# Running eight steps of the second pass as interleaved 64-row matmuls on the two row halves of the PE array

A Trainium2 kernel in raw Bass, reviewed for correctness before it was run.

## The reference

~~~python
import numpy as np
import jax
import jax.numpy as jnp
def _softmax(x, axis=-1):
    return jax.nn.softmax(x, axis=axis)
def _gelu(x):
    return jax.nn.gelu(x, approximate=True)
def _silu(x):
    return jax.nn.silu(x)
def _sigmoid(x):
    return jax.nn.sigmoid(x)
def _layernorm(x, axis=-1, eps=1e-05):
    m = jnp.mean(x, axis=axis, keepdims=True)
    v = jnp.var(x, axis=axis, keepdims=True)
    return (x - m) / jnp.sqrt(v + eps)
def _scatter_add(tgt, idx, src, axis=0):
    return tgt.at[idx].add(src)
def _segment_sum(src, seg, n):
    return jax.ops.segment_sum(src, seg, n)
kernel_name = 'mk_rec_standalone_d1_rec_r8_2b2dd8'
def setup_inputs(seed: int=0):
    np.random.seed(seed)
    _w = jnp.asarray
    def _rec_inputs():
        import jax
        import jax.numpy as jnp
        _rk = jax.random.key(seed)
        r_features = jax.random.uniform(jax.random.fold_in(_rk, 1), (1024, 2, 5128), jnp.float32, 0.0, 1)
        r_stm = 0.00782532 + 1.00527 * jax.random.normal(jax.random.fold_in(_rk, 2), (1024, 2, 1), jnp.float32)
        return (r_features, r_stm)
    r_features, r_stm = _rec_inputs()
    def _L0_rec_setup():
        import jax, jax.numpy as jnp
        import numpy as np
        B, P, NUM_FEATURES, M = (512, 2, 5128, 512)
        key = jax.random.key(seed)
        ks = jax.random.split(key, 8)
        return {'features': jax.random.uniform(ks[0], (B, P, NUM_FEATURES), dtype=jnp.float32), 'stm': jax.random.normal(ks[1], (B, P, 1), dtype=jnp.float32), 'W_ft': jax.random.normal(ks[2], (M, NUM_FEATURES), dtype=jnp.float32) * 0.01, 'b_ft': jax.random.normal(ks[3], (M,), dtype=jnp.float32) * 0.01, 'W1': jax.random.normal(ks[4], (32, 2 * M), dtype=jnp.float32) * 0.05, 'b1': jax.random.normal(ks[5], (32,), dtype=jnp.float32) * 0.05, 'W2': jax.random.normal(ks[6], (1, 32), dtype=jnp.float32) * 0.1, 'b2': jax.random.normal(ks[7], (1,), dtype=jnp.float32) * 0.1}
    _L0_rec_all = _L0_rec_setup()
    _L0_rec_in = {k: v for k, v in _L0_rec_all.items() if k in ('W_ft', 'b_ft', 'W1', 'b1', 'W2', 'b2')}
    del _L0_rec_all
    return {'r_features': r_features, 'r_stm': r_stm, 'L0_rec_W_ft': _L0_rec_in['W_ft'], 'L0_rec_b_ft': _L0_rec_in['b_ft'], 'L0_rec_W1': _L0_rec_in['W1'], 'L0_rec_b1': _L0_rec_in['b1'], 'L0_rec_W2': _L0_rec_in['W2'], 'L0_rec_b2': _L0_rec_in['b2']}
def reference(r_features, r_stm, L0_rec_W_ft, L0_rec_b_ft, L0_rec_W1, L0_rec_b1, L0_rec_W2, L0_rec_b2):
    import jax
    import jax.numpy as jnp
    def _L0_rec_ref(features, stm, W_ft, b_ft, W1, b1, W2, b2):
        import jax, jax.numpy as jnp
        import numpy as np
        B, P, NUM_FEATURES, M = (512, 2, 5128, 512)
        w = jnp.einsum('bpf,mf->bpm', features, W_ft) + b_ft
        accumulator = stm * w
        l1_x = jnp.clip(accumulator, 0.0, 1.0).reshape(features.shape[0], -1)
        l2_x = jnp.clip(l1_x @ W1.T + b1, 0.0, 1.0)
        return l2_x @ W2.T + b2
    y = _L0_rec_ref(r_features, r_stm, L0_rec_W_ft, L0_rec_b_ft, L0_rec_W1, L0_rec_b1, L0_rec_W2, L0_rec_b2)
    return y
_drawn_inputs = setup_inputs
def setup_inputs(seed=0):
    import zlib
    import numpy as np
    out = dict(_drawn_inputs(seed))
    spreads = {}
    factors = {'L0_rec_b_ft': 2.797}
    for name, (base, spread) in spreads.items():
        noise = np.random.default_rng([zlib.crc32(name.encode()), seed]).standard_normal(out[name].shape)
        drawn = base * np.exp(spread * noise) if base else spread * noise
        out[name] = jnp.asarray(drawn.astype(out[name].dtype))
    for name, factor in factors.items():
        out[name] = (out[name] * factor).astype(out[name].dtype)
    return out
~~~

## The kernel before

This version passed the check below.

~~~python
from contextlib import ExitStack
import concourse.bass as bass
from concourse import mybir
F32 = mybir.dt.float32
F32R = mybir.dt.float32r
ALU = mybir.AluOpType
ACT = mybir.ActivationFunctionType
P = 128
BANK = 512
HALF = 256
WARM_UP = 22
K_PAIRS = 20
COLS = 1024
MH = 256
PASSES = 3
STEPS = PASSES * K_PAIRS + K_PAIRS // 2
STAGED = 4
OPEN = 12
RAW = 6
RAW_HOME = 4
HI = 3
OPEN_HALVES = ((0, 0), (1, 0), (2, 0), (0, 1), (3, 0), (1, 1), (2, 1), (3, 1)) + tuple(
    (g, pos) for g in range(STAGED, OPEN) for pos in range(2))
TURN = 2 * K_PAIRS
LATE_S2 = STAGED
CLOSING = ((0, 0, 0, BANK), (1, 1, 0, BANK), (2, 2, 0, BANK), (3, 3, 0, HALF), (3, 4, HALF, BANK))
HALVES = (((0, 0, 0), (1, 1, 4)), ((1, 1, 0), (0, 0, 4)), ((1, 0, 0), (0, 1, 4)), ((0, 0, 0), (1, 1, 0)))
def pass_of(g):
    f = min(g // K_PAIRS, PASSES)
    return f, g - f * K_PAIRS
def feature_net(nc, x_p, w_p, x_rest, w_rest, stm, b_ft, w1_t, b1, w2_t, b2, out):
    L1 = w1_t.shape[2]
    Q = P // L1
    QB = BANK // Q
    M = 2 * MH
    UT = M // P
    PERSP = COLS // BANK
    KT1 = PERSP * UT
    R = 8
    ctx = ExitStack()
    with ctx:
        base = (nc.sbuf_base + 63) // 64 * 64
        place = [base]
        def sb(name, shape, dt=F32, at=None):
            nbytes = 4
            for n in shape[1:]:
                nbytes *= n
            offset = place[0] if at is None else at
            if at is None:
                place[0] += (nbytes + 63) // 64 * 64
            return nc.alloc_sbuf_tensor_at(name, shape, dt, offset=offset)
        def sem(name):
            return ctx.enter_context(nc.semaphore(name))
        CST = 2 * RAW_HOME
        TST = CST + 4
        KEPT = 2 * RAW
        OUT = TST + 8
        xs_at = place[0]
        xs = sb("xs", [P, TST + K_PAIRS, COLS])
        x_lo = [sb("x_lo_home", [P, CST, COLS], F32R, at=xs_at),
                sb("x_lo_early", [P, 4, COLS], F32R, at=xs_at + 4 * CST * COLS),
                sb("x_lo_late", [P, 4, COLS], F32R, at=xs_at + 4 * TST * COLS)]
        ws_at = place[0]
        ws = sb("ws", [P, KEPT + K_PAIRS, MH])
        w_lo = sb("w_lo", [P, RAW, 2, MH], F32R, at=ws_at)
        x_hi = sb("x_hi", [P, HI, 2, COLS], F32R)
        w_hi = sb("w_hi", [P, HI, 2, MH], F32R)
        c_at = place[0]
        c_early = sb("c_early", [P, 2, 2 * COLS])
        c_late = sb("c_late", [P, 2, 2 * COLS], at=xs_at + 4 * CST * COLS)
        c_all = [c_early[:, 0, :], c_early[:, 1, :], c_late[:, 0, :], c_late[:, 1, :]]
        open_x = sb("open_x", [P, STAGED, COLS], at=c_at)
        xr_raw = sb("xr_raw", [P, 2, COLS], at=c_at)
        wr_raw = sb("wr_raw", [P, 2, MH], at=c_at + 8 * COLS)
        xr_low = sb("xr_low", [P, 2, COLS], F32R, at=c_at)
        wr_low = sb("wr_low", [P, 2, MH], F32R, at=c_at + 8 * COLS)
        xr_at = place[0]
        xr = sb("xr", [P, 2, COLS], F32R)
        open_w = sb("open_w", [P, STAGED, MH], at=xr_at)
        wr = sb("wr", [P, 2, MH], F32R)
        stm_at = xs_at + 4 * (TST + 4) * COLS
        stm_all = sb("stm_all", [P, 2, COLS], at=stm_at)
        hid = sb("hid", [P, 2, QB], at=stm_at + 8 * COLS)
        res = sb("res", [Q, 2, QB], at=stm_at + 9 * COLS)
        b_ft_col = sb("b_ft_col", [P, UT])
        w1_sb = sb("w1_sb", [P, KT1, L1])
        b1_col = sb("b1_col", [P, 1])
        zero = sb("zero", [P, QB])
        w2_diag = sb("w2_diag", [P, Q])
        b2_col = sb("b2_col", [Q, 1])
        idle = sb("idle", [P, BANK // 2], mybir.dt.bfloat16)
        sums = ctx.enter_context(nc.psum_tensor("sums", [P, 8, BANK], F32))
        x_loaded = [sem(f"x_loaded{j}") for j in range(RAW)]
        w_loaded = [sem(f"w_loaded{j}") for j in range(RAW)]
        t_loaded = [sem(f"t_loaded{j}") for j in range(RAW)]
        s_loaded = [sem(f"s_loaded{j}") for j in range(RAW)]
        open_w_loaded = [sem(f"open_w_loaded{j}") for j in range(STAGED)]
        open_x_loaded = [sem(f"open_x_loaded{j}") for j in range(STAGED + 1)]
        open_hi = sem("open_hi")
        open_lo = sem("open_lo")
        a_done = sem("a_done")
        x_sum = sem("x_sum")
        w_sum = sem("w_sum")
        s_kept = sem("s_kept")
        x_hi_ready = sem("x_hi_ready")
        w_hi_ready = sem("w_hi_ready")
        x_lo_ready = sem("x_lo_ready")
        w_lo_ready = sem("w_lo_ready")
        step_done = sem("step_done")
        bank_full = sem("bank_full")
        drained = sem("drained")
        seeded = sem("seeded")
        half_moved = sem("half_moved")
        idle_zeroed = sem("idle_zeroed")
        rest_loaded = sem("rest_loaded")
        rest_hi = sem("rest_hi")
        rest_low = sem("rest_low")
        rest_ready = sem("rest_ready")
        rest_full = sem("rest_full")
        const_zeroed = sem("const_zeroed")
        zero_built = sem("zero_built")
        b_loaded = sem("b_loaded")
        head_loaded = sem("head_loaded")
        stm_loaded = sem("stm_loaded")
        c_sum = sem("c_sum")
        act_ready = sem("act_ready")
        last_sum = sem("last_sum")
        l1_seeded = sem("l1_seeded")
        l1_summed = sem("l1_summed")
        hid_ready = sem("hid_ready")
        l2_full = sem("l2_full")
        res_ready = sem("res_ready")
        stored = sem("stored")
        REST_DMAS = P // (2 * R) + Q
        HEAD_DMAS = 1 + 3 * Q
        def slot(g):
            return g % RAW if g < TURN else (g - TURN) % RAW
        def raw_x(g):
            n = slot(g)
            if n < RAW_HOME:
                return 2 * n
            return (CST if g < TURN else TST) + 2 * (n - RAW_HOME)
        def raw_w(g):
            return 2 * slot(g)
        def x_pair(g):
            f, k = pass_of(g)
            i = raw_x(g)
            j = TST + k if f < 2 else i + 1
            return xs[:, i:j + 1:j - i, :]
        def low_x(g):
            n = slot(g)
            if n < RAW_HOME:
                return x_lo[0][:, 2 * n:2 * n + 2, :]
            n = 2 * (n - RAW_HOME)
            return x_lo[1 if g < TURN else 2][:, n:n + 2, :]
        def w_pair(g):
            f, k = pass_of(g)
            i = raw_w(g)
            j = KEPT + k if f == 1 else i + 1
            return ws[:, i:j + 1:j - i, :]
        def loads_x(g):
            f, _ = pass_of(g)
            return 0 if g < STAGED else 2 if f == PASSES else 1
        def loads_w(g):
            f, _ = pass_of(g)
            return 2 if f == PASSES else 1
        def x_count(g):
            return 16 * sum(loads_x(i) for i in range(g + 1) if slot(i) == slot(g))
        def w_count(g):
            return 16 * sum(loads_w(i) for i in range(g + 1) if slot(i) == slot(g))
        def t_count(k):
            return 16 * (k // RAW + 1)
        def later(g):
            return g - OPEN + 1
        def pieces(g, pos):
            if (g, pos) == (0, 0) or (g < STAGED and pos == 1):
                return (0, BANK), (BANK, COLS)
            return ((0, COLS),)
        def halves_before(n):
            return sum(1 + len(pieces(*half)) for half in OPEN_HALVES[:n])
        def x_sums(g):
            return g + 1 + min(g + 1, STAGED)
        def kept_count(g):
            f, k = pass_of(g)
            if f == 0:
                return max(g + 1 - LATE_S2, 0)
            return K_PAIRS - LATE_S2 + k + 1 if f == 1 and k < LATE_S2 else K_PAIRS
        block = ctx.enter_context(nc.Block())
        @block.sync
        def _(sp):
            sp.dma_start(open_x[:, 0, 0:BANK], x_p[0, :, 0, 0:BANK]).then_inc(open_x_loaded[0], 16)
            sp.dma_start(open_x[:, 0, BANK:COLS], x_p[0, :, 0, BANK:COLS]).then_inc(open_x_loaded[STAGED], 16)
            for g, pos in OPEN_HALVES[1:2 * STAGED]:
                if pos == 0:
                    if g > 1:
                        sp.dma_start(open_w[:, g, :], w_p[g, :, 0, :]).then_inc(open_w_loaded[g], 16)
                    sp.dma_start(open_x[:, g, :], x_p[g, :, 0, :]).then_inc(open_x_loaded[g], 16)
                else:
                    sp.dma_start(ws[:, raw_w(g) + 1, :], w_p[g, :, 1, :]).then_inc(w_loaded[g], 16)
                    sp.dma_start(ws[:, KEPT + g, :], w_p[g, :, 2, :]).then_inc(s_loaded[g], 16)
                    sp.dma_start(xs[:, TST + g, :], x_p[g, :, 1, :]).then_inc(t_loaded[g], 16)
            for g in range(STAGED, STEPS):
                f, k = pass_of(g)
                if g in (TURN + RAW_HOME, TURN + RAW_HOME + 1):
                    sp.wait_ge(x_sum, x_sums(TURN + 2 * (g - TURN - RAW_HOME) + 1))
                elif TURN <= g < TURN + RAW_HOME:
                    sp.wait_ge(step_done, g - RAW_HOME + 1)
                elif g >= RAW:
                    sp.wait_ge(step_done, g - RAW + 1)
                i, j, n = raw_w(g), raw_x(g), slot(g)
                if f == 0:
                    sp.dma_start(ws[:, i:i + 2, :], w_p[k, :, 0:2, :]).then_inc(w_loaded[n], 16)
                    sp.dma_start(ws[:, KEPT + k, :], w_p[k, :, 2, :]).then_inc(s_loaded[n], 16)
                    sp.dma_start(xs[:, j, :], x_p[k, :, 0, :]).then_inc(x_loaded[n], 16)
                    sp.dma_start(xs[:, TST + k, :], x_p[k, :, 1, :]).then_inc(t_loaded[n], 16)
                elif f == 1:
                    sp.dma_start(ws[:, i:i + 2, :], w_p[k, :, 0:2, :]).then_inc(w_loaded[n], 16)
                    sp.dma_start(xs[:, j:j + 2, :], x_p[k, :, 1:3, :]).then_inc(x_loaded[n], 16)
                elif f == 2:
                    sp.dma_start(ws[:, i:i + 2, :], w_p[k, :, 2:4, :]).then_inc(w_loaded[n], 16)
                    sp.dma_start(xs[:, j:j + 2, :], x_p[k, :, 2:4, :]).then_inc(x_loaded[n], 16)
                else:
                    for pos in range(2):
                        sp.dma_start(ws[:, i + pos, :], w_p[2 * k + pos, :, 3, :]).then_inc(w_loaded[n], 16)
                        sp.dma_start(xs[:, j + pos, :], x_p[2 * k + pos, :, 3, :]).then_inc(x_loaded[n], 16)
                if g == TURN + 10:
                    sp.wait_ge(x_sum, x_sums(TURN + 5))
                    sp.dma_start(stm_all[:, :, :].rearrange("p h n -> p (h n)"),
                                 stm.rearrange("(a n) -> a n", a=1).broadcast_to([P, 2 * COLS]))\
                        .then_inc(stm_loaded, 16)
            for n, h in enumerate((1, 0)):
                sp.wait_ge(res_ready, n + 1)
                sp.dma_start(out.rearrange("(h q n) -> h q n", h=2, q=Q)[h], res[:, h, :]).then_inc(stored, 16)
            sp.wait_ge(stored, 32)
        @block.gpsimd
        def _(pool):
            pool.memset(zero[:, :], 0.0).then_inc(zero_built, 1)
            pool.memset(w2_diag[:, :], 0.0).then_inc(const_zeroed, 1)
            pool.wait_ge(step_done, 9)
            pool.dma_start(b_ft_col[:, :], b_ft).then_inc(b_loaded, 16)
            pool.dma_start(xr_raw[:, :, :], x_rest).then_inc(rest_loaded, 16)
            pool.dma_start(wr_raw[:, :, :], w_rest).then_inc(rest_loaded, 16)
            pool.dma_start(w1_sb[:, :, :], w1_t).then_inc(head_loaded, 16)
            pool.wait_ge(const_zeroed, 1)
            for q in range(Q):
                pool.dma_start(b1_col[q * L1:(q + 1) * L1, :], b1).then_inc(head_loaded, 16)
                pool.dma_start(w2_diag[q * L1:(q + 1) * L1, q:q + 1], w2_t).then_inc(head_loaded, 16)
                pool.dma_start(b2_col[q:q + 1, :], b2).then_inc(head_loaded, 16)
            pool.wait_ge(rest_low, 1)
            for q in range(2 * R, P, 4 * R):
                pool.dma_start(wr[q:q + 2 * R, :, :].bitcast(F32), wr_low[q:q + 2 * R, :, :].bitcast(F32))\
                    .then_inc(rest_ready, 16)
            pool.wait_ge(rest_low, 2)
            for q in range(R, P, 2 * R):
                pool.dma_start(xr[q:q + R, :, :].bitcast(F32), xr_low[q:q + R, :, :].bitcast(F32))\
                    .then_inc(rest_ready, 16)
        @block.scalar
        def _(sc):
            def open_half(n, g, pos):
                if g >= HI:
                    sc.wait_ge(step_done if pos else a_done, g - HI + 1)
                if pos == 0 and g < STAGED:
                    sc.wait_ge(open_w_loaded[g], 16)
                    nc.scalar.activation(w_hi[:, g % HI, 0, :], open_w[:, g, :], ACT.Copy).then_inc(open_hi, 1)
                    sc.wait_ge(open_x_loaded[g], 16)
                    for i, (a, b) in enumerate(pieces(g, 0)):
                        if i:
                            sc.wait_ge(open_x_loaded[STAGED], 16)
                        nc.scalar.activation(x_hi[:, g % HI, 0, a:b], open_x[:, g, a:b], ACT.Copy).then_inc(open_hi, 1)
                elif pos == 0:
                    sc.wait_ge(w_loaded[slot(g)], w_count(g))
                    nc.scalar.activation(w_hi[:, g % HI, 0, :], ws[:, raw_w(g), :], ACT.Copy).then_inc(open_hi, 1)
                    sc.wait_ge(x_loaded[slot(g)], x_count(g))
                    nc.scalar.activation(x_hi[:, g % HI, 0, :], xs[:, raw_x(g), :], ACT.Copy).then_inc(open_hi, 1)
                else:
                    sc.wait_ge(w_sum, g + 1)
                    nc.scalar.activation(w_hi[:, g % HI, 1, :], ws[:, raw_w(g) + 1, :], ACT.Copy)\
                        .then_inc(open_hi, 1)
                    parts = pieces(g, 1)
                    for i, (a, b) in enumerate(parts):
                        sc.wait_ge(x_sum, x_sums(g) - len(parts) + i + 1)
                        nc.scalar.activation(x_hi[:, g % HI, 1, a:b], xs[:, TST + g, a:b], ACT.Copy)\
                            .then_inc(open_hi, 1)
            def round_step(g):
                f, k = pass_of(g)
                sc.wait_ge(step_done, g - HI + 1)
                if f < PASSES:
                    sc.wait_ge(w_sum, g + 1)
                    if f == 1 and k < LATE_S2:
                        sc.wait_ge(s_kept, kept_count(g))
                else:
                    sc.wait_ge(w_loaded[slot(g)], w_count(g))
                nc.scalar.activation(w_hi[:, g % HI, :, :], w_pair(g), ACT.Copy).then_inc(w_hi_ready, 1)
                if f < PASSES:
                    sc.wait_ge(x_sum, x_sums(g))
                else:
                    sc.wait_ge(x_loaded[slot(g)], x_count(g))
                nc.scalar.activation(x_hi[:, g % HI, :, :], x_pair(g), ACT.Copy).then_inc(x_hi_ready, 1)
            def seed(b):
                sc.wait_ge(drained, 16 + b + 1)
                nc.scalar.activation(sums[:, b, :], c_all[0][:, b * BANK:(b + 1) * BANK], ACT.Identity,
                                     bias=b_ft_col[:, b // 2:b // 2 + 1]).then_inc(seeded, 1)
            def seed_again(b):
                sc.wait_ge(c_sum, 4)
                sc.wait_ge(drained, 16 + b + 1)
                nc.scalar.activation(sums[:, b, :], c_all[3][:, (b - 4) * BANK:(b - 3) * BANK], ACT.Copy)\
                    .then_inc(seeded, 1)
            def drain(f, banks=range(8)):
                for b in banks:
                    if b < 7:
                        sc.wait_ge(bank_full, 7 * f + b + 1)
                    else:
                        sc.wait_ge(step_done, K_PAIRS * (f + 1))
                    half, n = divmod(b, 4)
                    src = sums[:, b, :]
                    cols = slice(n * BANK, (n + 1) * BANK)
                    if f == 0:
                        nc.scalar.activation(c_all[half][:, cols], src, ACT.Copy).then_inc(drained, 1)
                    elif f == 1:
                        bias = b_ft_col[:, 2 + n // 2:3 + n // 2]
                        if half == 0:
                            nc.scalar.activation(c_all[2][:, cols], src, ACT.Copy).then_inc(drained, 1)
                        else:
                            nc.scalar.activation(c_all[3][:, cols], src, ACT.Identity, bias=bias)\
                                .then_inc(drained, 1)
                    else:
                        m = 2 * half + n // 2
                        to = xs[:, OUT + 2 * half + n // 2, (n % 2) * BANK:(n % 2 + 1) * BANK]
                        nc.scalar.activation(to, src, ACT.Identity, bias=b_ft_col[:, m:m + 1])\
                            .then_inc(drained, 1)
                        if 2 <= b <= 3:
                            seed(b - 2)
                        if b == 3:
                            seed(2)
                            seed(3)
            for g in range(2):
                sc.dma_start(open_w[:, g, :], w_p[g, :, 0, :]).then_inc(open_w_loaded[g], 16)
            for n, (g, pos) in enumerate(OPEN_HALVES):
                open_half(n, g, pos)
            for g in range(OPEN, STEPS):
                if g == 14:
                    sc.wait_ge(rest_loaded, 16 * 2)
                    nc.scalar.activation(wr[:, :, :], wr_raw[:, :, :], ACT.Copy).then_inc(rest_hi, 1)
                if g == 15:
                    nc.scalar.activation(xr[:, :, :], xr_raw[:, :, :], ACT.Copy).then_inc(rest_hi, 1)
                if g == K_PAIRS + 2:
                    sc.wait_ge(rest_ready, 16 * REST_DMAS)
                    drain(0)
                if g == TURN + 2:
                    sc.wait_ge(b_loaded, 16)
                    drain(1)
                if g == 3 * K_PAIRS + 1:
                    drain(2, range(4))
                if g == 3 * K_PAIRS + 2:
                    drain(2, range(4, 8))
                if g == 3 * K_PAIRS + 5:
                    for b in range(4, 8):
                        seed_again(b)
                round_step(g)
            sc.wait_ge(head_loaded, 16 * HEAD_DMAS)
            sc.wait_ge(zero_built, 1)
            sc.wait_ge(c_sum, 14)
            for n in range(2):
                nc.scalar.activation(sums[:, 6 + n, 0:QB], zero[:, :], ACT.Identity,
                                     bias=b1_col[:, 0:1]).then_inc(l1_seeded, 1)
            sc.wait_ge(step_done, STEPS - 2)
            nc.scalar.activation(sums[:, 4, HALF:BANK], sums[:, 3, HALF:BANK], ACT.Copy).then_inc(half_moved, 1)
        @block.vector
        def _(dve):
            def open_low(n, g, pos):
                before = halves_before(n)
                if pos == 0 and g < STAGED:
                    w_src, x_src = open_w[:, g, :], open_x[:, g, :]
                elif pos == 0:
                    w_src, x_src = ws[:, raw_w(g), :], xs[:, raw_x(g), :]
                else:
                    w_src, x_src = ws[:, raw_w(g) + 1, :], xs[:, TST + g, :]
                dve.wait_ge(open_hi, before + 1)
                nc.vector.tensor_tensor(w_lo[:, slot(g), pos, :], w_src, w_hi[:, g % HI, pos, :].bitcast(F32),
                                        ALU.subtract).then_inc(open_lo, 1)
                for i, (a, b) in enumerate(pieces(g, pos)):
                    dve.wait_ge(open_hi, before + 2 + i)
                    nc.vector.tensor_tensor(low_x(g)[:, pos, a:b], x_src[:, a:b],
                                            x_hi[:, g % HI, pos, a:b].bitcast(F32), ALU.subtract)\
                        .then_inc(open_lo, 1)
            def sums_of(g):
                f, k = pass_of(g)
                i, j, n = raw_w(g), raw_x(g), slot(g)
                staged = g < STAGED
                dve.wait_ge(w_loaded[n], w_count(g))
                if f == 0:
                    if staged:
                        dve.wait_ge(open_w_loaded[g], 16)
                    dve.wait_ge(s_loaded[n], t_count(k))
                    nc.vector.tensor_tensor(ws[:, i + 1, :], ws[:, i + 1, :], ws[:, KEPT + k, :], ALU.add)\
                        .then_inc(w_sum, 1)
                    dve.wait_ge(t_loaded[n], t_count(k))
                    if staged:
                        dve.wait_ge(open_x_loaded[g], 16)
                        if g == 0:
                            dve.wait_ge(open_x_loaded[STAGED], 16)
                    else:
                        dve.wait_ge(x_loaded[n], x_count(g))
                    b11 = open_x[:, g, :] if staged else xs[:, j, :]
                    for a, b in pieces(g, 1):
                        nc.vector.tensor_tensor(xs[:, TST + k, a:b], xs[:, TST + k, a:b], b11[:, a:b],
                                                ALU.subtract).then_inc(x_sum, 1)
                    if k >= LATE_S2:
                        dve.wait_ge(w_sum, g + 1)
                        nc.vector.tensor_tensor(ws[:, KEPT + k, :], ws[:, i + 1, :], ws[:, i, :], ALU.subtract)\
                            .then_inc(s_kept, 1)
                elif f == 1:
                    nc.vector.tensor_tensor(ws[:, i, :], ws[:, i, :], ws[:, i + 1, :], ALU.subtract)\
                        .then_inc(w_sum, 1)
                    if k < LATE_S2:
                        dve.wait_ge(w_sum, g + 1)
                        nc.vector.tensor_tensor(ws[:, KEPT + k, :], ws[:, KEPT + k, :], ws[:, i, :], ALU.subtract)\
                            .then_inc(s_kept, 1)
                    dve.wait_ge(x_loaded[n], x_count(g))
                    nc.vector.tensor_tensor(x_pair(g), xs[:, j + 1:j + 2, :].broadcast_to([P, 2, COLS]),
                                            x_pair(g), ALU.subtract).then_inc(x_sum, 1)
                elif f == 2:
                    dve.wait_ge(s_kept, K_PAIRS)
                    nc.vector.tensor_tensor(ws[:, i + 1, :], ws[:, i + 1, :], ws[:, KEPT + k, :], ALU.subtract)\
                        .then_inc(w_sum, 1)
                    dve.wait_ge(x_loaded[n], x_count(g))
                    nc.vector.tensor_tensor(xs[:, j + 1, :], xs[:, j + 1, :], xs[:, TST + k, :], ALU.subtract)\
                        .then_inc(x_sum, 1)
            def low_step(g):
                dve.wait_ge(s_kept, kept_count(g))
                dve.wait_ge(w_hi_ready, later(g))
                nc.vector.tensor_tensor(w_lo[:, slot(g), :, :], w_pair(g),
                                        w_hi[:, g % HI, :, :].bitcast(F32), ALU.subtract).then_inc(w_lo_ready, 1)
                dve.wait_ge(x_hi_ready, later(g))
                nc.vector.tensor_tensor(low_x(g), x_pair(g),
                                        x_hi[:, g % HI, :, :].bitcast(F32), ALU.subtract).then_inc(x_lo_ready, 1)
            def combine(block_, m, other, after):
                cols = slice(m * COLS, (m + 1) * COLS)
                dve.wait_ge(drained, after)
                nc.vector.tensor_tensor(c_all[block_][:, cols], c_all[block_][:, cols], other, ALU.add)\
                    .then_inc(c_sum, 1)
            def scale(block_, h, m, src, summed):
                cols = slice(m * COLS, (m + 1) * COLS)
                dve.wait_ge(stm_loaded, 16)
                dve.wait_ge(c_sum, summed)
                nc.vector.tensor_tensor(c_all[block_][:, cols], src, stm_all[:, h, :], ALU.mult)\
                    .then_inc(c_sum, 1)
            def clip(block_, summed):
                dve.wait_ge(c_sum, summed)
                nc.vector.tensor_scalar(c_all[block_][:, :], c_all[block_][:, :], 0.0, 1.0, ALU.max, ALU.min)\
                    .then_inc(act_ready, 1)
            def hidden(n, h):
                dve.wait_ge(l1_summed, n + 1)
                nc.vector.tensor_scalar(hid[:, h, :], sums[:, 6 + n, 0:QB], 0.0, 1.0,
                                        ALU.max, ALU.min).then_inc(hid_ready, 1)
            def result(n, h):
                dve.wait_ge(head_loaded, 16 * HEAD_DMAS)
                dve.wait_ge(l2_full, n + 1)
                nc.vector.tensor_scalar(res[:, h, :], sums[0:Q, 4 + n, 0:QB],
                                        b2_col[:, 0:1], None, ALU.add).then_inc(res_ready, 1)
            nc.vector.memset(idle[:, :], 0.0).then_inc(idle_zeroed, 1)
            for n, (g, pos) in enumerate(OPEN_HALVES):
                if pos if g < STAGED else not pos:
                    sums_of(g)
                open_low(n, g, pos)
            sums_of(OPEN)
            fourth = PASSES * K_PAIRS
            for g in range(OPEN, STEPS):
                low_first = TURN - 1 <= g < TURN + 3
                if low_first:
                    low_step(g)
                if g + 1 < STEPS:
                    sums_of(g + 1)
                if not low_first:
                    low_step(g)
                if g == 14:
                    dve.wait_ge(rest_hi, 1)
                    nc.vector.tensor_tensor(wr_low[:, :, :], wr_raw[:, :, :], wr[:, :, :].bitcast(F32),
                                            ALU.subtract).then_inc(rest_low, 1)
                if g == 15:
                    dve.wait_ge(rest_hi, 2)
                    nc.vector.tensor_tensor(xr_low[:, :, :], xr_raw[:, :, :], xr[:, :, :].bitcast(F32),
                                            ALU.subtract).then_inc(rest_low, 1)
                for m in range(2):
                    cols = slice(m * COLS, (m + 1) * COLS)
                    if g == TURN + 5 + m:
                        combine(3, m, c_all[2][:, cols], 16)
                    if g == TURN + 8 + m:
                        dve.wait_ge(c_sum, m + 1)
                        combine(3, m, c_all[1][:, cols], 16)
                    if g == fourth:
                        combine(1, m, xs[:, OUT + m, :], 20)
                    if g == fourth + 1:
                        scale(1, 1, m, c_all[1][:, cols], m + 5)
                    if g == fourth + 3:
                        combine(2, m, xs[:, OUT + 2 + m, :], 24)
                    if g == fourth + 4:
                        scale(2, 0, m, c_all[2][:, cols], m + 9)
                if g == fourth + 2:
                    clip(1, 8)
                if g == fourth + 5:
                    clip(2, 12)
                    dve.wait_ge(rest_full, 1)
                    for m in range(2):
                        scale(3, 1, m, sums[:, 4 + 2 * m:6 + 2 * m, :].rearrange("p b n -> p (b n)"), 12)
                if g == fourth + 6:
                    clip(3, 14)
            hidden(0, 1)
            for n, (b, src, lo, hi) in enumerate(CLOSING):
                cols = slice(b * BANK + lo, b * BANK + hi)
                dve.wait_ge(bank_full, 7 * PASSES + n + 1)
                nc.vector.scalar_tensor_tensor(out=c_all[0][:, cols], in0=sums[:, src, lo:hi], scalar=1.0,
                                               in1=stm_all[:, 0, (b % 2) * BANK + lo:(b % 2) * BANK + hi],
                                               op0=ALU.mult, op1=ALU.mult).then_inc(last_sum, 1)
                dve.wait_ge(last_sum, n + 1)
                nc.vector.tensor_scalar(c_all[0][:, cols], c_all[0][:, cols], 0.0, 1.0, ALU.max, ALU.min)\
                    .then_inc(act_ready, 1)
            hidden(1, 0)
            result(0, 1)
            result(1, 0)
        @block.tensor
        def _(pe):
            def product(bank, w, x, m, c, start, stop=False):
                return nc.tensor.matmul(sums[:, bank, :], w[:, m * P:(m + 1) * P], x[:, c * BANK:(c + 1) * BANK],
                                        start=start, stop=stop, skip_group_check=True)
            def operands(g, wpos, xpos):
                return (w_hi[:, g % HI, wpos, :], w_lo[:, slot(g), wpos, :],
                        x_hi[:, g % HI, xpos, :], low_x(g)[:, xpos, :])
            def open_products(n, g, pos):
                before = halves_before(n)
                _, _, bank = HALVES[0][pos]
                wh, wl, xh, xl = operands(g, pos, pos)
                split = len(pieces(g, pos)) > 1
                groups = ((0,), (1,)) if split else ((0, 1),)
                for i, cs in enumerate(groups):
                    pe.wait_ge(open_hi, before + 2 + i)
                    for c in cs:
                        for m in range(2):
                            product(bank + m * 2 + c, wh, xh, m, c, g == 0)
                    pe.wait_ge(open_lo, before + 1)
                    for m in range(2):
                        for c in cs:
                            product(bank + m * 2 + c, wl, xh, m, c, False)
                    pe.wait_ge(open_lo, before + 2 + i)
                    for c in cs:
                        for m in range(2):
                            mm = product(bank + m * 2 + c, wh, xl, m, c, False)
                mm.then_inc(step_done if pos else a_done, 1)
            def step(g):
                f, k = pass_of(g)
                last = g == STEPS - 1 or (f < PASSES and k == K_PAIRS - 1)
                for n, (wpos, xpos, bank) in enumerate(HALVES[f]):
                    wh, wl, xh, xl = operands(g, wpos, xpos)
                    first = k == 0 and (n == 0 or f < PASSES)
                    start = first and (f == 0 or (f == 1 and bank == 4))
                    if n == 0:
                        pe.wait_ge(w_hi_ready, later(g))
                        pe.wait_ge(x_hi_ready, later(g))
                        if last:
                            pe.wait_ge(w_lo_ready, later(g))
                            pe.wait_ge(x_lo_ready, later(g))
                    for m in range(2):
                        for c in range(PERSP):
                            b = bank + m * 2 + c
                            if first:
                                if f < PASSES:
                                    pe.wait_ge(drained, 8 * (f - 1) + b + 1)
                                else:
                                    pe.wait_ge(seeded, b + 1)
                            product(b, wh, xh, m, c, start)
                            if last and f < PASSES:
                                product(b, wh, xl, m, c, False)
                                mm = product(b, wl, xh, m, c, False, stop=True)
                                if not (n == 1 and m == 1 and c == PERSP - 1):
                                    mm.then_inc(bank_full, 1)
                        if last and f < PASSES:
                            continue
                        if n == 0 and m == 0 and not last:
                            pe.wait_ge(w_lo_ready, later(g))
                            pe.wait_ge(x_lo_ready, later(g))
                        for c in range(PERSP):
                            product(bank + m * 2 + c, wh, xl, m, c, False)
                        for c in range(PERSP):
                            mm = product(bank + m * 2 + c, wl, xh, m, c, False)
                mm.then_inc(step_done, 1)
            def closing():
                pe.wait_ge(w_lo_ready, later(STEPS - 1))
                pe.wait_ge(x_lo_ready, later(STEPS - 1))
                for n, (b, dst, lo, hi) in enumerate(CLOSING):
                    m, c = divmod(b, PERSP)
                    if b == 3:
                        pe.wait_ge(half_moved, 1)
                    for g in (STEPS - 2, STEPS - 1):
                        for pos in range(2):
                            wh, wl, xh, xl = operands(g, pos, pos)
                            for w, x in ((wh, xh), (wh, xl), (wl, xh)):
                                mm = nc.tensor.matmul(sums[:, dst, lo:hi], w[:, m * P:(m + 1) * P],
                                                      x[:, c * BANK + lo:c * BANK + hi], start=False,
                                                      stop=g == STEPS - 1 and pos == 1, skip_group_check=True)
                    mm.then_inc(bank_full, 1)
                first_layer(1, 2, 3)
                for n, (b, _, lo, hi) in enumerate(CLOSING):
                    pe.wait_ge(act_ready, 3 + n + 1)
                    mm = first_layer(1, 0, b, lo // QB, hi // QB)
                mm.then_inc(l1_summed, 1)
                second_layer(0, 1)
                second_layer(1, 0)
            def rest_rows(bank, w_block, h):
                for m in range(2):
                    for c in range(PERSP):
                        q = 32 * (m * 2 + c)
                        mm = nc.tensor.matmul(sums[:, bank + m * 2 + c, :],
                                              wr[q:q + 32, w_block, m * P:(m + 1) * P],
                                              xr[q:q + 32, h, c * BANK:(c + 1) * BANK], start=False, stop=False,
                                              skip_group_check=True)
                return mm
            def first_layer(n, block_, b, q_from=0, q_to=Q):
                m, c = divmod(b, PERSP)
                k = c * UT + 2 * (block_ // 2) + m
                for q in range(q_from, q_to):
                    mm = nc.tensor.matmul(sums[q * L1:(q + 1) * L1, 6 + n, 0:QB], w1_sb[:, k, :],
                                          c_all[block_][:, b * BANK + q * QB:b * BANK + (q + 1) * QB],
                                          start=False, stop=b == 3 and block_ in (0, 3),
                                          skip_group_check=True)
                return mm
            def second_layer(n, h):
                pe.wait_ge(hid_ready, n + 1)
                nc.tensor.matmul(sums[0:Q, 4 + n, 0:QB], w2_diag[:, :], hid[:, h, :],
                                 start=True, stop=True).then_inc(l2_full, 1)
            pe.wait_ge(idle_zeroed, 1)
            for _ in range(WARM_UP):
                nc.tensor.matmul(sums[:, 7, 0:BANK // 2], idle[:, 0:P], idle[:, :], start=True, stop=True)
            for n, (g, pos) in enumerate(OPEN_HALVES):
                open_products(n, g, pos)
            for g in range(OPEN, STEPS - 2):
                step(g)
                if g == TURN + 9:
                    pe.wait_ge(rest_ready, 16 * REST_DMAS)
                    rest_rows(0, 0, 1)
                    rest_rows(4, 1, 0)
                if g == PASSES * K_PAIRS + 3:
                    pe.wait_ge(seeded, 8)
                    rest_rows(4, 1, 1).then_inc(rest_full, 1)
                    rest_rows(0, 0, 0)
            pe.wait_ge(head_loaded, 16 * HEAD_DMAS)
            pe.wait_ge(l1_seeded, 2)
            pe.wait_ge(act_ready, 3)
            for b in range(4):
                first_layer(0, 1, b)
            for b in range(4):
                mm = first_layer(0, 3, b)
            mm.then_inc(l1_summed, 1)
            for b in range(3):
                first_layer(1, 2, b)
            closing()
def kernel(**inputs):
    import numpy as np
    import concourse.bacc as bacc
    from concourse.bass_utils import run_bass_kernel_spmd
    arr = {k: np.asarray(v) for k, v in inputs.items()}
    x = arr["r_features"]
    w = arr["L0_rec_W_ft"]
    B, PERSP, F = x.shape
    half = B // 2
    full = 2 * K_PAIRS * P
    x_t = x.reshape(2, half, PERSP, F).transpose(3, 0, 2, 1).reshape(F, 2, PERSP * half)
    x_k = x_t[:full].reshape(K_PAIRS, 2, P, 2, COLS)
    x_p = np.stack([x_k[:, 0, :, 0], x_k[:, 0, :, 1], x_k[:, 1, :, 1], x_k[:, 1, :, 0]], axis=2)
    w_k = w.T[:full].reshape(K_PAIRS, 2, P, 2, MH)
    w_p = np.stack([w_k[:, 0, :, 0], w_k[:, 0, :, 1], w_k[:, 1, :, 1], w_k[:, 1, :, 0]], axis=2)
    rest = F - full
    x_rest = np.ascontiguousarray(np.tile(x_t[full:], (P // rest, 1, 1)))
    w_rest = np.ascontiguousarray(np.tile(w.T[full:].reshape(rest, 2, MH), (P // rest, 1, 1)))
    laid_out = {
        "x_p": np.ascontiguousarray(x_p),
        "w_p": np.ascontiguousarray(w_p),
        "x_rest": x_rest,
        "w_rest": w_rest,
        "stm": np.ascontiguousarray(
            arr["r_stm"].reshape(2, half, PERSP).transpose(0, 2, 1)).reshape(-1),
        "b_ft": np.ascontiguousarray(arr["L0_rec_b_ft"].reshape(-1, 128).T),
        "w1_t": np.ascontiguousarray(arr["L0_rec_W1"].T.reshape(-1, 128, 32).transpose(1, 0, 2)),
        "b1": arr["L0_rec_b1"].reshape(-1, 1),
        "w2_t": np.ascontiguousarray(arr["L0_rec_W2"].T),
        "b2": arr["L0_rec_b2"].reshape(1, 1),
    }
    nc = bacc.Bacc("TRN2", target_bir_lowering=False, num_devices=1, dynamic_dma_scratch_size=4096)
    args = [nc.dram_tensor(k, a.shape, mybir.dt.from_np(a.dtype), kind="ExternalInput").ap()
            for k, a in laid_out.items()]
    out = nc.dram_tensor("out", (B,), F32, kind="ExternalOutput").ap()
    feature_net(nc, *args, out)
    r = run_bass_kernel_spmd(nc, [laid_out], core_ids=[0])
    return r.results[0]["out"].reshape(B, 1)
~~~

## The change

For steps 26 to 33, `step_by_rows` replaces each 128-row matmul by two 64-row matmuls, one on partitions 0 to 63 and one on partitions 64 to 127, issued alternately so that both halves of the array work at once. The halves always target different bank groups: in the first turn the upper half fills banks 0 to 3 while the lower half fills banks 4 to 7, and in the second turn they swap. Two new semaphores, `up_rows` and `low_rows`, together with `step_done`, let a half enter a bank only after the other half has finished there. The sums and the hand-offs to the other engines stay as in `step`.

~~~diff
--- before.py
+++ after.py
@@ -7,8 +7,9 @@
 ACT = mybir.ActivationFunctionType
 P = 128
 BANK = 512
 HALF = 256
+HB = P // 2
 WARM_UP = 22
 K_PAIRS = 20
 COLS = 1024
 MH = 256
@@ -22,8 +23,9 @@
 OPEN_HALVES = ((0, 0), (1, 0), (2, 0), (0, 1), (3, 0), (1, 1), (2, 1), (3, 1)) + tuple(
     (g, pos) for g in range(STAGED, OPEN) for pos in range(2))
 TURN = 2 * K_PAIRS
 LATE_S2 = STAGED
+BY_ROWS = (K_PAIRS + 6, K_PAIRS + 14)
 CLOSING = ((0, 0, 0, BANK), (1, 1, 0, BANK), (2, 2, 0, BANK), (3, 3, 0, HALF), (3, 4, HALF, BANK))
 HALVES = (((0, 0, 0), (1, 1, 4)), ((1, 1, 0), (0, 0, 4)), ((1, 0, 0), (0, 1, 4)), ((0, 0, 0), (1, 1, 0)))
 def pass_of(g):
     f = min(g // K_PAIRS, PASSES)
@@ -107,8 +109,10 @@
         x_lo_ready = sem("x_lo_ready")
         w_lo_ready = sem("w_lo_ready")
         step_done = sem("step_done")
         bank_full = sem("bank_full")
+        up_rows = sem("up_rows")
+        low_rows = sem("low_rows")
         drained = sem("drained")
         seeded = sem("seeded")
         half_moved = sem("half_moved")
         idle_zeroed = sem("idle_zeroed")
@@ -545,8 +549,39 @@
                     for c in cs:
                         for m in range(2):
                             mm = product(bank + m * 2 + c, wh, xl, m, c, False)
                 mm.then_inc(step_done if pos else a_done, 1)
+            def step_by_rows(g):
+                f, _ = pass_of(g)
+                steps = g - BY_ROWS[0]
+                ops = [operands(g, wpos, xpos) for wpos, xpos, _ in HALVES[f]]
+                first_bank = [bank for _, _, bank in HALVES[f]]
+                pe.wait_ge(w_hi_ready, later(g))
+                pe.wait_ge(x_hi_ready, later(g))
+                for turn in range(2):
+                    for b in range(4):
+                        m, c = divmod(b, PERSP)
+                        for i in range(3):
+                            for side, (q, other, done) in enumerate(((0, low_rows, up_rows), (HB, up_rows, low_rows))):
+                                n = (turn + side) % 2
+                                wh, wl, xh, xl = ops[n]
+                                w, x = ((wh, xh), (wh, xl), (wl, xh))[i]
+                                if turn == 0 and b == 0 and i == 1 and side == 0:
+                                    pe.wait_ge(w_lo_ready, later(g))
+                                    pe.wait_ge(x_lo_ready, later(g))
+                                if i == 0 and (turn or steps):
+                                    if side == 0 and turn == 0 and b == 3:
+                                        pe.wait_ge(step_done, g)
+                                    else:
+                                        each = 7 if side == 0 else 8
+                                        pe.wait_ge(other, each * steps + (b + 1 if turn else 4 + b + 1 - each))
+                                mm = nc.tensor.matmul(sums[:, first_bank[n] + b, :],
+                                                      w[q:q + HB, m * P:(m + 1) * P],
+                                                      x[q:q + HB, c * BANK:(c + 1) * BANK], start=False,
+                                                      stop=False, skip_group_check=True)
+                                if i == 2 and not (turn and b == 3 and side):
+                                    mm.then_inc(done, 1)
+                mm.then_inc(step_done, 1)
             def step(g):
                 f, k = pass_of(g)
                 last = g == STEPS - 1 or (f < PASSES and k == K_PAIRS - 1)
                 for n, (wpos, xpos, bank) in enumerate(HALVES[f]):
@@ -632,9 +667,12 @@
                 nc.tensor.matmul(sums[:, 7, 0:BANK // 2], idle[:, 0:P], idle[:, :], start=True, stop=True)
             for n, (g, pos) in enumerate(OPEN_HALVES):
                 open_products(n, g, pos)
             for g in range(OPEN, STEPS - 2):
-                step(g)
+                if BY_ROWS[0] <= g < BY_ROWS[1]:
+                    step_by_rows(g)
+                else:
+                    step(g)
                 if g == TURN + 9:
                     pe.wait_ge(rest_ready, 16 * REST_DMAS)
                     rest_rows(0, 0, 1)
                     rest_rows(4, 1, 0)
~~~

## The check

The check is the build for the chip, then a run in the instruction-level simulator with its race detector on. The run must end, and the outputs must be finite and agree with the reference within bounds. The ways it can end:

A. it passes
B. a data race: two accesses to the same memory (SBUF, PSUM or DRAM) that nothing orders, a PSUM bank conflict among them
C. a semaphore race: a wait that different increments can meet, or an increment or clear that is not ordered with a wait and can change what the wait sees
D. deadlock or hang: instructions wait on each other for ever, whether the build finds the cycle, the simulator stops, or the run times out
E. NaN or inf turns up in an output or on the way
F. wrong values: finite, but they differ from the reference by more than the check allows
G. a read of memory that was never written or still holds another tile's data, or an access out of bounds
H. the build refuses the kernel: no space, an operand or instruction that the hardware rules do not allow, or a check of the builder such as low-precision accumulation
I. the chip stops the program with an error

## The review, before the run

**Coverage of the product.** For `g` in 26..33, `pass_of` gives f = 1, so `HALVES[1]` is `((1, 1, 0), (0, 0, 4))`. With `n = (turn + side) % 2`, entry 0 gets rows 0..63 in turn 0 and rows 64..127 in turn 1. Entry 1 gets them the other way round. Each visit issues the same three products as `step`. Every (entry, m, c, row half) is therefore added once. `start=False` is right because k is 6..13, neither the first nor the last step of the pass. Only the order of the fp32 sums changes.

**Same bank from two row tiles.** This is the main hazard. The Trainium skill's PSUM page says that writes from different row tiles to one bank and quadrant need software ordering. `up_rows` rises 8 per step. `low_rows` rises 7, because the last side-1 matmul increments `step_done` instead. With s = `steps`:
- Turn 1, side 0, bank 4+b waits for `low_rows` ≥ 7s+b+1, which is side 1's turn-0 visit to that bank.
- Turn 1, side 1, bank b waits for `up_rows` ≥ 8s+b+1, which is side 0's turn-0 visit.
- Turn 0, side 0, bank b ≤ 2 waits for 7s+b−2 = 7(s−1)+4+b+1, the previous step's turn-1 visit. For b = 3 that increment does not exist, and the code uses `pe.wait_ge(step_done, g)`. Steps 0..g−1 give exactly g.
- Turn 0, side 1, bank 4+b waits for 8s+b−3 = 8(s−1)+4+b+1, including b = 3 at 8s.

Each increment sits on `i == 2`, the visit's last matmul, and each wait precedes `i == 0`. All four cases match.

**Entering and leaving.** At s = 0, turn 0 has no bank wait; the earlier writers are full 128-row matmuls of step 25, which share rows with both tiles. Step 34 follows with full tiles. The passing kernel already crosses both boundaries without a PE self-wait: `step(49)`, then `rest_rows(4, 1, 0)` on 32-row tiles into the same banks, then `step(50)`.

**`step_done` as release of operands.** This deserves the least trust. The last increment sits on a side-1 matmul, and no wait in that step covers side 0's whole turn 1. ACT rewrites `x_hi`/`w_hi` and SP reloads slots on this count. The Trainium skill's TensorE page says matmuls complete in program order even across tiles. The old kernel already relied on this: `rest_rows(4, 1, 1).then_inc(rest_full, 1)` increments only on the q = 96 matmul, yet DVE reads banks 4..7, written by all four row tiles. That passed the detector.

**Deadlock.** The new waits are on PE's own semaphores, and every matching increment is earlier in PE program order. The waits for `w_hi_ready`, `x_hi_ready`, `w_lo_ready` and `x_lo_ready` use the same `later(g)`. The low waits come before the first use of `xl` or `wl`, at i = 1, side 0. `step_done` still rises once per step, so SP, ACT and Pool counts hold.

**Semaphore races.** `up_rows` is raised only by side 0 and `low_rows` only by side 1. Both are monotonic, reach 64 and 56, and are never cleared.

**Build rules.** Slices start at partitions 0 and 64 with 64 rows, and stationary and moving operands share the partition range. Output is 512 fp32 columns, one bank. F32R operands on partial row tiles already build in `rest_rows`. No matmul receives two increments, and two more semaphores fit.

**Uninitialised data.** No new buffers. All eight banks hold pass-1 partial sums since step 20, so accumulation lands on written elements.

Chances: A 90%, B 4%, C 1%, D 1%, E 0.5%, F 1.5%, G 0.5%, H 1%, I 0.5%.

Forecast: A

## The result

The version passed the check. It also gave the right result on a Trainium2 chip.

## An earlier try

An earlier version of this change deadlocked:

~~~text
DeadlockException: Deadlock detected!
simulate(): machine quiescent with 13 timeline(s) still parked — deadlock:
  core 0 I-1341: parked on SemWait { wait: SyncWait { sync_type: semaphore, id: 140, ant_name: Some("w_hi_ready"), wait_mode: sem_ge_imm, wait_value: Some(22), wait_reg: None }, receive_overhead_ns: 7 }
  core 0 I-1343: parked on DeviceAcquire { device: Engine { engine: DVE, component: WAIT_STAGE }, role: OTHER, parts: DeviceParts { mask: 65535, mode: 0 } }
  core 0 I-1345: parked on DeviceAcquire { device: Engine { engine: DVE, component: WAIT_STAGE }, role: OTHER, parts: DeviceParts { mask: 65535, mode: 0 } }
  core 0 I-1347: parked on DeviceAcquire { device: Engine { engine: DVE, component: WAIT_STAGE }, role: OTHER, parts: DeviceParts { mask: 65535, mode: 0 } }
  core 0 I-1349: parked on DeviceAcquire { device: Engine { engine: DVE, component: WAIT_STAGE }, role: OTHER, parts: DeviceParts { mask: 65535, mode: 0 } }
  core 0 I-226: parked on SemWait { wait: SyncWait { sync_type: semaphore, id: 143, ant_name: Some("step_done"), wait_mode: sem_ge_imm, wait_value: Some(31), wait_reg: None }, receive_overhead_ns: 0 }
[cut]
~~~

From that version to this one:

~~~diff
--- before.py
+++ after.py
@@ -552,7 +552,7 @@
                 mm.then_inc(step_done if pos else a_done, 1)
             def step_by_rows(g):
                 f, _ = pass_of(g)
-                before = 8 * (g - BY_ROWS[0])
+                steps = g - BY_ROWS[0]
                 ops = [operands(g, wpos, xpos) for wpos, xpos, _ in HALVES[f]]
                 first_bank = [bank for _, _, bank in HALVES[f]]
                 pe.wait_ge(w_hi_ready, later(g))
@@ -568,8 +568,12 @@
                                 if turn == 0 and b == 0 and i == 1 and side == 0:
                                     pe.wait_ge(w_lo_ready, later(g))
                                     pe.wait_ge(x_lo_ready, later(g))
-                                if i == 0 and (turn or before):
-                                    pe.wait_ge(other, before - 4 + 4 * turn + b + 1)
+                                if i == 0 and (turn or steps):
+                                    if side == 0 and turn == 0 and b == 3:
+                                        pe.wait_ge(step_done, g)
+                                    else:
+                                        each = 7 if side == 0 else 8
+                                        pe.wait_ge(other, each * steps + (b + 1 if turn else 4 + b + 1 - each))
                                 mm = nc.tensor.matmul(sums[:, first_bank[n] + b, :],
                                                       w[q:q + HB, m * P:(m + 1) * P],
                                                       x[q:q + HB, c * BANK:(c + 1) * BANK], start=False,
~~~

## Why

**The counts of the two new semaphores.** In each step by rows, side 0 finishes eight bank visits and raises `up_rows` eight times. Side 1 also finishes eight, but `if i == 2 and not (turn and b == 3 and side):` leaves out its last one, which raises `step_done` instead. So `low_rows` rises by seven a step. This version follows that with `each = 7 if side == 0 else 8`, where side 0 waits on `low_rows` and side 1 on `up_rows`.

**What the earlier try shows.** It used `before = 8 * (g - BY_ROWS[0])` and `pe.wait_ge(other, before - 4 + 4 * turn + b + 1)` for both sides.

With s = g − 26, side 0 in turn 0 then needs `low_rows` ≥ 8s + b − 3. The matmuls issued before that wait give 7s + b. For s up to 3 the count suffices.

At s = 4 (g = 30), turn 0, b = 0, the wait needs 29 and there are 28. The 29th increment is on side 1's `i == 2` matmul of the same b, which stands after the wait in the same PE stream. The PE therefore waits for its own later instruction.

The trace fits. Step 30 never ends, so `step_done` stays at 30. The value 31 is what ACT needs before round step 33 (`g - HI + 1`) and what SP needs before it loads step 36 (`g - RAW + 1`). The vector engine, in low step 33, needs `w_hi_ready` 22, which is `later(33)`. The PE's own parked wait is not among the lines shown, so its place rests on the count.

**Why the present waits are always met.** Turn by turn, needed against already issued:
- turn 0, side 0, b ≤ 2: 7s + b − 2 against 7s + b;
- turn 0, side 1: 8s + b − 3 against 8s + b;
- turn 1, side 0: 7s + b + 1 against 7s + 4 + b;
- turn 1, side 1: 8s + b + 1 against 8s + 4 + b.

Each needed value is the increment of the other side's last visit to that bank, and each semaphore is raised by one side only, in issue order.

**The one visit without a count.** For turn 0, side 0, b = 3, the earlier visit is the one that raised `step_done`. The line `pe.wait_ge(step_done, g)` names it: steps 0 to g − 1 give exactly g. With the general formula the value would be 7s + 1, which the current step's first side-1 visit supplies. That would not deadlock, but it would no longer name the earlier writer (not run).

**Release of operands.** The final `step_done` is on a side-1 matmul, and side 0's last matmul stands directly before it. No wait covers that one within the step. It holds because matmuls complete in program order, row tiles included.

**The sums.** Every product of `HALVES[1]` is split once into rows 0 to 63 and 64 to 127. `start=False` adds onto partial sums already in the banks: `step` starts banks 4 to 7 afresh at step 20, while banks 0 to 3 carry on from the start at step 0.

**Not settled.** No run leaves out the bank waits, so nothing shows whether the race detector would object without them. Entry from step 25 and exit to step 34 have no bank wait; the passing kernel crosses between full and 32-row tiles likewise around `rest_rows(4, 1, 0)`.

## On a chip

Nothing here shows whether the simulator would notice two row tiles writing one bank and quadrant together; the Trainium skill's PSUM page says that on the chip this raises error 1004, or gives silently wrong sums with very narrow outputs. Here the chip gave the right result; how many runs were made is not shown.

## The review in hindsight

The forecast was right. The step that decided it was the observation that `low_rows` "rises 7, because the last side-1 matmul increments `step_done` instead", followed by checking all four kinds of wait with separate factors 7 and 8, and the b = 3 exception by itself. That is the very point on which the earlier try failed.

One real thinness: under deadlock the review states that "every matching increment is earlier in PE program order" without writing the issued count beside the needed one. The conclusion is correct, with margins of two or more for the counted waits and none for `step_done`, but a reader has to work the margins out from the earlier visits that the review names. The same comparison at s = 4 is what exposes the earlier version: 29 needed, 28 issued.

The place it trusted least, `step_done` as the release of operands, held in the simulator and on the chip, which agrees with the reason the review gave.

## What to carry to other kernels

When a loop's last increment is diverted to another semaphore, count the increments per trip again for every wait on the first one. A drift of one per trip can stay hidden for several trips: here it closed only at the fifth step, so work needed against issued over the whole loop and not just its first trips. When an engine waits on a semaphore that it alone raises, the increments that meet the wait must stand earlier in its stream. For a visit whose increment was diverted, check which semaphore its wait names: no increment of the first one sits on that visit any more.
